# A change to a kernel

A Trainium2 kernel in raw Bass. Each change is traced through the code before it is run; then its result is given, and at the end why.

## The inputs

From the reference program:

~~~python
kernel_name = 'mk_macaron_d1_jaxref_r8_f9e9f6'
_drawn_inputs = setup_inputs
def setup_inputs(seed: int=0):
    np.random.seed(seed)
    _w = jnp.asarray
    def _L0_attn_setup():
        import jax, jax.numpy as jnp
        import numpy as np
        B, S, E = (4, 256, 128)
        HIDDEN = 128
        HEADS = 16
        key = jax.random.key(seed)
        k0, k1, k2, k3, k4 = jax.random.split(key, 5)
        inputs = jax.random.normal(k0, (B, S, E), dtype=jnp.float32)
        W_qkv = jax.random.normal(k1, (E, 3 * HIDDEN), dtype=jnp.float32) * 0.02
        b_qkv = jnp.zeros((3 * HIDDEN,), dtype=jnp.float32)
        W_out = jax.random.normal(k2, (HIDDEN, HIDDEN), dtype=jnp.float32) * 0.02
        b_out = jnp.zeros((HIDDEN,), dtype=jnp.float32)
        return {'inputs': inputs, 'W_qkv': W_qkv, 'b_qkv': b_qkv, 'W_out': W_out, 'b_out': b_out}
    _L0_attn_in = _L0_attn_setup()
    def _L0_ffn_setup():
        import jax, jax.numpy as jnp
        import numpy as np
        HIDDEN = 128
        MOE_FF = 64
        SHARED_FF = 352
        NUM_EXPERTS = 16
        TOP_K = 2
        NORM_TOPK = True
        key = jax.random.key(seed)
        ks = jax.random.split(key, 8)
        s = 0.02
        return {'layer_input': jax.random.normal(ks[0], (1, 256, HIDDEN), dtype=jnp.float32), 'gate_w': jax.random.normal(ks[1], (NUM_EXPERTS, HIDDEN), dtype=jnp.float32) * s, 'w_gate_up': jax.random.normal(ks[2], (NUM_EXPERTS, HIDDEN, 2 * MOE_FF), dtype=jnp.float32) * s, 'w_down': jax.random.normal(ks[3], (NUM_EXPERTS, MOE_FF, HIDDEN), dtype=jnp.float32) * s, 'shared_w_gate': jax.random.normal(ks[4], (SHARED_FF, HIDDEN), dtype=jnp.float32) * s, 'shared_w_up': jax.random.normal(ks[5], (SHARED_FF, HIDDEN), dtype=jnp.float32) * s, 'shared_w_down': jax.random.normal(ks[6], (HIDDEN, SHARED_FF), dtype=jnp.float32) * s, 'shared_gate_w': jax.random.normal(ks[7], (1, HIDDEN), dtype=jnp.float32) * s}
    _L0_ffn_in = _L0_ffn_setup()
    _d = {'L0_attn_inputs': _L0_attn_in['inputs'], 'L0_attn_W_qkv': _L0_attn_in['W_qkv'], 'L0_attn_b_qkv': _L0_attn_in['b_qkv'], 'L0_attn_W_out': _L0_attn_in['W_out'], 'L0_attn_b_out': _L0_attn_in['b_out'], 'L0_ffn_gate_w': _L0_ffn_in['gate_w'], 'L0_ffn_w_gate_up': _L0_ffn_in['w_gate_up'], 'L0_ffn_w_down': _L0_ffn_in['w_down'], 'L0_ffn_shared_w_gate': _L0_ffn_in['shared_w_gate'], 'L0_ffn_shared_w_up': _L0_ffn_in['shared_w_up'], 'L0_ffn_shared_w_down': _L0_ffn_in['shared_w_down'], 'L0_ffn_shared_gate_w': _L0_ffn_in['shared_gate_w']}
    _x0 = _d['L0_attn_inputs']
    _d['L0_attn_inputs'] = jax.random.normal(jax.random.fold_in(jax.random.key(seed), 1), (16, 256, 128), dtype=_x0.dtype)
    del _x0
    return _d
def setup_inputs(seed=0):
    import zlib
    import numpy as np
    out = dict(_drawn_inputs(seed))
    spreads = {'L0_attn_b_qkv': (0.0, 0.8), 'L0_attn_b_out': (0.0, 0.1)}
    factors = {'L0_attn_W_qkv': 7.103,
     'L0_attn_W_out': 6.207,
     'L0_ffn_gate_w': 8.0,
     'L0_ffn_w_gate_up': 8.0,
     'L0_ffn_w_down': 8.0,
     'L0_ffn_shared_w_gate': 8.0,
     'L0_ffn_shared_w_up': 8.0,
     'L0_ffn_shared_w_down': 8.0,
     'L0_ffn_shared_gate_w': 8.0}
    for name, (base, spread) in spreads.items():
        noise = np.random.default_rng([zlib.crc32(name.encode()), seed]).standard_normal(out[name].shape)
        drawn = base * np.exp(spread * noise) if base else spread * noise
        out[name] = jnp.asarray(drawn.astype(out[name].dtype))
    for name, factor in factors.items():
        out[name] = (out[name] * factor).astype(out[name].dtype)
    return out
~~~

## The kernel

This version passes the check below. Parts that the changes do not touch are left out, as marked.

~~~python
from contextlib import ExitStack
import concourse.bass as bass
from concourse import mybir
F32 = mybir.dt.float32
F32R = mybir.dt.float32r
U32 = mybir.dt.uint32
ALU = mybir.AluOpType
ACT = mybir.ActivationFunctionType
AX = mybir.AxisListType
P = 128
BATCH, SEQ, D = 16, 256, 128
TOK = BATCH * SEQ
NT = TOK // P
BT = 4
BLK = BT * P
NBLK = TOK // BLK
EXPERTS, FF, SHARED = 16, 64, 352
NPAIR = EXPERTS * FF // P
NSH = -(-SHARED // P)
NC = NPAIR + NSH
NR = 18
GATE = EXPERTS
EPS = 1e-5
SCALE = (2 * D) ** -0.5
NEG = -(2.0 ** 127)
NJ, DH = 16, 8
HT = 16
KD, KM = 3 * DH, 3 * DH + 2
RG = 32
VC = DH + 1
CW = 3 * P
OR = 0
OC = NR
OG, OU, OD = 0, P, 2 * P
OQ = OC + NC * CW
OK, OV, OO = OQ + P, OQ + 2 * P, OQ + 3 * P
WC = OO + P
PIECES = ((0, OC), (OC, OC + CW), (OC + CW, OC + 3 * CW), (OC + 3 * CW, OC + 7 * CW), (OC + 7 * CW, OQ), (OQ, WC))
PIECE_OF_CHUNK = {0: 1, 1: 2, 3: 3, 7: 4}
PH = NBLK * NC
LAG = 4
NA, NH, NSG = 4, 4, 3
NX = 3
HS = 128
LB = 15
LP = LB + 5
NRING = 12
NPR = 4
SP0 = 3 * P
OUT_T = (61, 62, 65, 69)
# ... lines 51 to 61 stand in the diff
            return ctx.enter_context(nc.sbuf_tensor(name, shape, dt))
        def sem(name):
            return ctx.enter_context(nc.semaphore(name))
        def dram(name, shape):
            return nc.dram_tensor(name, shape, F32, kind="Internal").ap()
        ps = ctx.enter_context(nc.psum_tensor("ps", [P, 8 * BLK], F32))
        def bank(i):
            return ps[:, i * BLK:(i + 1) * BLK]
        G, H, Y, T, R, X = (0, 1), (2, 3), bank(4), bank(5), bank(6), bank(7)
        O = X
        x = sb("x", [P, NT, D])
        wh, wl = sb("wh", [P, WC], F32R), sb("wl", [P, WC], F32R)
        ident, iota = sb("ident", [P, P]), sb("iota", [P, BT * EXPERTS])
        identr = sb("identr", [P, P], F32R)
        mask_raw, maskr = sb("mask_raw", [P, 4 * P]), sb("maskr", [P, 4 * P], F32R)
        ones = sb("ones", [P, P], F32R)
        bo_raw, bo_h, bo_l = sb("bo_raw", [P, P]), sb("bo_h", [P, P], F32R), sb("bo_l", [P, P], F32R)
        bq, bk, bv = sb("bq", [P, 1]), sb("bk", [P, 1]), sb("bv", [P, 1])
        half = sb("half", [P, BT])
        spare = sb("spare", [P, 1])
        spare2 = sb("spare2", [1, 4])
        xh, xl = sb("xh", [P, NX, BLK], F32R), sb("xl", [P, NX, BLK], F32R)
        cq = sb("cq", [P, 2 * 9 * BLK])
        C = cq[:, :].rearrange("p (s c n) -> p s c n", s=2, c=9)
        stage = (cq[:, 0:2 * 2048].rearrange("p (q j t) -> p q j t", q=2, j=NJ),
                 cq[:, 10 * BLK:10 * BLK + 2 * 2048].rearrange("p (q j t) -> p q j t", q=2, j=NJ))
        with ExitStack() as early:
            raw = early.enter_context(nc.sbuf_tensor("raw", [P, WC], F32))
        qo, ko = sb("qo", [P, NRING, SEQ], F32R), sb("ko", [P, NRING, SEQ], F32R)
        with ExitStack() as early:
            act = early.enter_context(nc.sbuf_tensor("act", [P, NA, BLK], F32))
            ah = early.enter_context(nc.sbuf_tensor("ah", [P, NH, BLK], F32R))
            al = early.enter_context(nc.sbuf_tensor("al", [P, NH, BLK], F32R))
        prob = sb("prob", [P, NPR, 12, P])
        with ExitStack() as early:
            xh2, xl2, qh, ql, kh, kl = [early.enter_context(nc.sbuf_tensor(k, [P, BLK], F32R)) for k in (
                "xh2", "xl2", "qh", "ql", "kh", "kl")]
            vt = early.enter_context(nc.sbuf_tensor("vt", [P, 8, 64], F32))
        ot0, sat, rs_b = sb("ot0", [P, NJ, P]), sb("sat", [P, BLK]), sb("rs_b", [P, BLK])
        after = sb("after", [P, BLK])
        with ExitStack() as early:
            sg = early.enter_context(nc.sbuf_tensor("sg", [P, NSG, BLK], F32))
            y_sb = early.enter_context(nc.sbuf_tensor("y_sb", [P, BLK], F32))
        ot = (sb("ot1", [P, NJ, P]), ot0)
        xn, xn2 = sb("xn", [P, BT, P]), sb("xn2", [P, BT, P])
        comb, combT = sb("comb", [P, BT, NR]), sb("combT", [NR, BLK])
        stats, mv = sb("stats", [P, BT, 6]), sb("mv", [P, BT, 2])
        stats2, mv2 = sb("stats2", [P, BT, 6]), sb("mv2", [P, BT, 2])
        veps, nmean, rstd, nmr = [sb(k, [P, BT]) for k in ("veps", "nmean", "rstd", "nmr")]
        veps2, nmean2, rstd2, nmr2 = [sb(k, [P, BT]) for k in ("veps2", "nmean2", "rstd2", "nmr2")]
        gap, th = sb("gap", [P, BT, 2]), sb("th", [P, BT, 2])
        tidx = sb("tidx", [P, BT, 8], U32)
        lgs = sb("lgs", [P, BT * NR])
        scr = sb("scr", [P, 196])
        top, wgt, com2 = sb("top", [P, BT, 8]), sb("wgt", [P, BT, 2]), sb("com2", [P, BT, EXPERTS])
        plus = sb("plus", [P, 1])
        sah, sal = sb("sah", [P, BLK], F32R), sb("sal", [P, BLK], F32R)
        sums = sb("sums", [P, 64])
        vsb = sb("vsb", [P, 3, VC, 64])
        rm, rm3 = sb("rm", [P, 2, 32]), sb("rm3", [P, 2, 16, 3])
        mh, ml = sb("mh", [32, 2, P], F32R), sb("ml", [32, 2, P], F32R)
        c_d = dram("c_d", (2 * NBLK, NR, BLK))
        q_d, k_d = dram("q_d", (NBLK, NJ, KD, BLK)), dram("k_d", (NBLK, NJ, KD, BLK))
        v_d = dram("v_d", (NBLK, 8, D, 64))
        s_d = dram("s_d", (NBLK, DH, NJ * BLK))
        r_d = dram("r_d", (NBLK, NJ, BLK))
        w_ld, w_hi = [sem(f"w_ld{i}") for i in range(6)], sem("w_hi")
        w_lo = [sem(f"w_lo{i}") for i in range(6)]
        x_ld = [sem(f"x_ld{i}") for i in range(4)]
        c_ld, i_ld, k_ld = sem("c_ld"), sem("i_ld"), sem("k_ld")
        pre, onz, bias_ok, zo, msk, bo_ok = sem("pre"), sem("onz"), sem("bias_ok"), sem("zo"), sem("msk"), sem("bo_ok")
        g_up, h_up, silu, prod, scaled, hi, lo, down = [sem(k) for k in (
            "g_up", "h_up", "silu", "prod", "scaled", "hi", "lo", "down")]
        yc, yt, xup, osem = sem("yc"), sem("yt"), sem("xup"), sem("osem")
        st, ag, ve, rs, nm, xnd, xt, xhd, xld = [sem(k) for k in (
            "st", "ag", "ve", "rs", "nm", "xnd", "xt", "xhd", "xld")]
        lgp, tp, gapd, ti, tanh, thd, ohd, cmd, cbd, ct, cTd = [sem(k) for k in (
            "lgp", "tp", "gapd", "ti", "tanh", "thd", "ohd", "cmd", "cbd", "ct", "cTd")]
        lgd, sec = sem("lgd"), sem("sec")
        c_wr, c_rd = sem("c_wr"), (sem("c_rd0"), sem("c_rd1"))
        st2, ag2, ve2, rs2, nm2, xnd2, xt2, xhd2, xld2 = [sem(k) for k in (
            "st2", "ag2", "ve2", "rs2", "nm2", "xnd2", "xt2", "xhd2", "xld2")]
        qp, kp, vp, qhd, khd, qld, kld, vhd = [sem(k) for k in (
            "qp", "kp", "vp", "qhd", "khd", "qld", "kld", "vhd")]
        q_wr, k_wr, v_wr = sem("q_wr"), sem("k_wr"), sem("v_wr")
        l_qk, l_v = (sem("l_qk0"), sem("l_qk1")), [sem(f"l_v{i}") for i in range(3)]
        qcp, kcp = sem("qcp"), sem("kcp")
        sn, fd, rmd, sc, ex, cz, pv, on = [sem(k) for k in ("sn", "fd", "rmd", "sc", "ex", "cz", "pv", "on")]
        mhd, mld, mr = sem("mhd"), sem("mld"), (sem("mr0"), sem("mr1"))
# ... lines 151 to 157 stand in the diff
        def xblk(r):
            k = (r % NBLK) * BT
            return x[:, k:k + BT, :]
        def dve_stats_tile(e, r, t):
            if r < NBLK:
                i = min(r, 2) if r < 4 else 3
                e.wait_ge(x_ld[i], 16)
            elif r - NBLK < NOUT:
                e.wait_ge(xup2, BT * (r - NBLK) + t + 1)
            else:
                e.wait_ge(xup2, BT * NOUT)
                e.wait_ge(xq, r - NBLK - NOUT + 1)
            if r and t == 0:
                e.wait_ge(ag, r)
            ins = e.bn_stats(stats[:, t, :], xtile(r, t))
            if t == BT - 1:
                ins.then_inc(st, 1)
        def dve_stats(e, r):
            for t in range(BT):
                dve_stats_tile(e, r, t)
        def dve_aggr(e, r):
            e.wait_ge(st, r + 1)
            if r:
                e.wait_ge(ve, r)
            e.memset(spare[:, :], 0.0)
            for t in range(BT):
                ins = e.bn_aggr(mv[:, t, :], stats[:, t, :])
            ins.then_inc(ag, 1)
        def pool_rstd(e, r):
            e.wait_ge(ag, r + 1)
            if r:
                e.wait_ge(xnd, r)
            e.tensor_scalar(veps[:, :], mv[:, :, 1], EPS, None, ALU.add)
            e.tensor_scalar(nmean[:, :], mv[:, :, 0], -1.0, None, ALU.mult).then_inc(ve, 1)
            e.wait_ge(ve, r + 1)
            e.tensor_tensor(rstd[:, :], veps[:, :], half[:, :], ALU.pow).then_inc(rs, 1)
            e.wait_ge(rs, r + 1)
            e.tensor_tensor(nmr[:, :], nmean[:, :], rstd[:, :], ALU.mult).then_inc(nm, 1)
        def act_xn_tile(e, r, t):
            if t == 0:
                e.wait_ge(nm, r + 1)
                if r:
                    e.wait_ge(xt, r)
            ins = e.activation(xn[:, t, :], xtile(r, t), ACT.Identity, bias=nmr[:, t:t + 1], scale=rstd[:, t:t + 1])
            if t == BT - 1:
                ins.then_inc(xnd, 1)
        def act_xn(e, r):
            for t in range(BT):
                act_xn_tile(e, r, t)
        def pe_xt(e, r):
            e.wait_ge(xnd, r + 1)
            if r == 0:
                e.wait_ge(i_ld, 16)
            elif r < 4 or r >= NBLK:
                e.wait_ge(xld, r)
            else:
                e.wait_ge(vhd, r - 3)
            if r == NBLK + 2:
                e.wait_ge(on, 32)
            for t in range(BT):
                ins = e.transpose(X[:, t * P:(t + 1) * P], xn[:, t, :], ident[:, :])
            ins.then_inc(xt, 1)
        def act_xh(e, r):
            e.wait_ge(xt, r + 1)
            if r >= NX:
                e.wait_ge(h_up, NC * (r - NX + 1))
                e.wait_ge(lgp, r - NX + 1)
            e.activation(xh[:, r % NX, :], X, ACT.Copy).then_inc(xhd, 1)
# ... lines 226 to 238 stand in the diff
                e.wait_ge(w_lo[0], 1)
            if r:
# ... lines 241 to 247 stand in the diff
            one1, one2, com1 = [s[:, i * 64:(i + 1) * 64].rearrange("p (t n) -> p t n", n=EXPERTS) for i in range(3)]
            return one1, one2, com1, s[:, 192:196].rearrange("p (t n) -> p t n", n=1)
        def dve_logits(e, r):
            e.wait_ge(lgp, r + 1)
            e.tensor_copy(lgs[:, :], R[:, 0:BT * NR]).then_inc(lgd, 1)
        def dve_top_tile(e, r, t):
            if t == 0:
                e.wait_ge(lgd, r + 1)
                if r:
                    e.wait_ge(thd, r)
                e.tensor_copy(gap[:, :, 1:2], lg[:, :, GATE:GATE + 1])
            ins = e.max(top[:, t, :], lg[:, t, 0:EXPERTS])
            if t == BT - 1:
                ins.then_inc(tp, 1)
        def dve_top(e, r):
            for t in range(BT):
                dve_top_tile(e, r, t)
        def dve_index_tile(e, r, t):
            _, _, _, second = parts(r)
            if t == 0:
                e.wait_ge(tp, r + 1)
                e.tensor_copy(second, top[:, :, 1:2]).then_inc(sec, 1)
            ins = e.max_index(tidx[:, t, :], top[:, t, :], lg[:, t, 0:EXPERTS])
            if t == BT - 1:
                ins.then_inc(ti, 1)
                e.wait_ge(sec, r + 1)
                e.tensor_tensor(gap[:, :, 0:1], top[:, :, 0:1], second, ALU.subtract).then_inc(gapd, 1)
        def dve_index(e, r):
            for t in range(BT):
                dve_index_tile(e, r, t)
        def act_tanh(e, r):
            e.wait_ge(gapd, r + 1)
            if r:
                e.wait_ge(cmd, r)
                e.wait_ge(ct, r)
            else:
                e.wait_ge(zo, 1)
            e.activation(th[:, :, :], gap[:, :, :], ACT.Tanh, scale=0.5).then_inc(thd, 1)
            e.wait_ge(thd, r + 1)
# ... lines 287 to 299 stand in the diff
            e.wait_ge(tanh, r + 1)
            e.tensor_tensor(com1, one1, wgt[:, :, 0:1].to_broadcast([P, BT, EXPERTS]), ALU.mult)
            e.tensor_tensor(com2[:, :, :], one2, wgt[:, :, 1:2].to_broadcast([P, BT, EXPERTS]), ALU.mult).then_inc(cmd, 1)
        def combined(e, r):
            _, _, com1, _ = parts(r)
            e.wait_ge(cmd, r + 1)
            e.tensor_tensor(comb[:, :, 0:EXPERTS], com1, com2[:, :, :], ALU.add).then_inc(cbd, 1)
        def pe_ct(e, r):
            e.wait_ge(cbd, r + 1)
            if r:
                e.wait_ge(cTd, r)
            if r == NBLK + 2:
                e.wait_ge(xq, 1)
            elif r >= 3:
                e.wait_ge(xup, r - 2)
            for t in range(BT):
                ins = e.transpose(T[0:NR, t * P:(t + 1) * P], comb[:, t, :], ident[:, :])
            ins.then_inc(ct, 1)
        def act_ct(e, r):
            e.wait_ge(ct, r + 1)
            if r:
                e.wait_ge(c_wr, 16 * r)
            e.activation(combT[:, :], T[0:NR, :], ACT.Copy).then_inc(cTd, 1)
        def sp_c_write(e, r):
            e.wait_ge(cTd, r + 1)
            e.dma_start(c_d[r], combT[:, :]).then_inc(c_wr, 16)
        def sp_c_read(e, r):
            e.wait_ge(c_wr, 16 * (r + 1))
            if r == NBLK:
                e.wait_ge(qcp, 28)
                e.wait_ge(kcp, 28)
            elif r == NBLK + 1:
                e.wait_ge(qcp, 32)
                e.wait_ge(kcp, 32)
            elif r >= 2:
                e.wait_ge(scaled, NC * (r - 1))
            s = r % 2
            for h in range(2):
                e.dma_start(C[h * FF:(h + 1) * FF, s, 0:NPAIR, :],
                            c_d[r, 0:EXPERTS, :].rearrange("(c h) n -> h c n", h=2)[h].partition_broadcast(FF)).then_inc(c_rd[s], 16)
            e.dma_start(C[:, s, NPAIR, :], c_d[r, GATE, :].partition_broadcast(P)).then_inc(c_rd[s], 16)
        def three(e, o, w0, a_hi, a_lo, first, last):
            e.matmul(o, wh[:, w0:w0 + P], a_hi, start=first, stop=False)
            e.matmul(o, wl[:, w0:w0 + P], a_hi, start=False, stop=False)
            return e.matmul(o, wh[:, w0:w0 + P], a_lo, start=False, stop=last)
        def pe_gate(e, n):
            b, c = n // NC, n % NC
            w0 = OC + c * CW
            if c == 0:
                e.wait_ge(xld, b + 1)
# ... lines 350 to 355 left out
            three(e, bank(G[n % 2]), w0 + OG, xh[:, b % NX, :], xl[:, b % NX, :], True, True).then_inc(g_up, 1)
        def pe_hidden(e, n):
# ... lines 358 to 363 left out
            three(e, bank(H[n % 2]), w0 + OU, xh[:, b % NX, :], xl[:, b % NX, :], True, True).then_inc(h_up, 1)
# ... lines 365 to 367 left out
        def pe_down(e, n):
            b, c = n // NC, n % NC
            e.wait_ge(lo, n + 1)
            if c == 0:
                if b:
                    e.wait_ge(yc, b)
                if b == NBLK:
                    e.wait_ge(ex, 4 * 64)
# ... lines 376 to 383 left out
        def act_hi(e, n):
# ... lines 385 to 387 left out
            e.activation(ah[:, n % NH, :], act[:, n % NA, :], ACT.Copy).then_inc(hi, 1)
# ... lines 389 to 403 left out
        def pool_lo(e, n):
# ... lines 405 to 407 left out
            e.tensor_tensor(al[:, n % NH, :], act[:, n % NA, :], ah[:, n % NH, :].bitcast(F32), ALU.subtract).then_inc(lo, 1)
        def act_y(e, b):
# ... lines 410 to 412 left out
            e.activation(y_sb[:, :], Y, ACT.Copy).then_inc(yc, 1)
        def pe_y(e, b):
            e.wait_ge(yc, b + 1)
            e.wait_ge(cTd, min(b + 3, NBLK) if b < NBLK else min(b + 3, 2 * NBLK))
            if b >= NBLK:
                e.wait_ge(xq, min(b - NBLK + 2, NBLK - NOUT))
# ... lines 419 to 456 left out
        def pe_xt2(e, b):
            e.wait_ge(xnd2, b + 1)
            e.wait_ge(xld, min(b + 4, NBLK))
# ... lines 460 to 464 left out
        def act_xh2(e, b):
# ... lines 466 to 468 left out
            e.activation(xh2[:, :], X, ACT.Copy).then_inc(xhd2, 1)
        def dve_xl2(e, b):
            e.wait_ge(xhd2, b + 1)
            e.tensor_tensor(xl2[:, :], X, xh2[:, :].bitcast(F32), ALU.subtract).then_inc(xld2, 1)
# ... lines 473 to 477 left out
        def pe_k(e, b):
# ... lines 479 to 481 left out
            three(e, R, OK, xh2[:, :], xl2[:, :], True, True).then_inc(kp, 1)
# ... lines 483 to 492 left out
        def dve_ql(e, b):
            e.wait_ge(qhd, b + 1)
            e.scalar_tensor_tensor(ql[:, :], X, bq[:, 0:1], qh[:, :].bitcast(F32), ALU.add, ALU.subtract).then_inc(qld, 1)
        def act_kh(e, b):
# ... lines 497 to 499 left out
            e.activation(kh[:, :], R, ACT.Identity, bias=bk[:, 0:1]).then_inc(khd, 1)
        def dve_kl(e, b):
            e.wait_ge(khd, b + 1)
            e.scalar_tensor_tensor(kl[:, :], R, bk[:, 0:1], kh[:, :].bitcast(F32), ALU.add, ALU.subtract).then_inc(kld, 1)
# ... lines 504 to 530 left out
        def sp_v_read(e, b):
# ... lines 532 to 534 left out
            else:
                e.wait_ge(vone, 1)
            e.dma_start(vsb[:, b % 3, 0:DH, :], v_d[b].rearrange("t (j e) n -> (t j) e n", e=DH)).then_inc(l_v[b % 3], 16)
        def act_q_order(e, k):
# ... lines 539 to 544 left out
            if k >= 6:
                e.wait_ge(sc, 8 * (k - 5))
            u, t0 = (2 * k) % NRING, (k % 4) * 2 * HT
            e.activation(qo[:, u:u + 2, :].rearrange("p u (b j t) -> p (u b) j t", b=2, t=8),
                         stage[b % 2][:, 0, :, t0:t0 + 2 * HT].rearrange("p j (k t) -> p k j t", t=8), ACT.Copy).then_inc(qcp, 1)
        def pool_k_order(e, k):
# ... lines 551 to 555 left out
            if k >= 6:
                e.wait_ge(sc, 8 * (k - 5))
# ... lines 558 to 565 left out
        def pe_scores(e, a):
# ... lines 567 to 571 left out
            for i in range(2):
                r = slice(RG * (g0 + i), RG * (g0 + i) + KD)
                e.matmul(bank(g0 + i)[:, P:3 * P], qo[r, s, P:2 * P], ko[r, s, :], start=False, stop=True,
                         skip_group_check=True, tile_position=(RG * (g0 + i), 0))
            for i in range(2):
                r = slice(RG * (g0 + i), RG * (g0 + i) + KD)
# ... lines 578 to 593 left out
        def dve_ml(e, q, o):
            e.wait_ge(mhd, q + 1)
            e.tensor_tensor(ml[:, q % 2, :], o[0:32, :], mh[:, q % 2, :].bitcast(F32), ALU.subtract).then_inc(mld, 1)
# ... lines 597 to 600 left out
        def pe_weight_mask(e, b):
            k = 2 * b
            if k >= 3:
                e.wait_ge(ex, k - 2)
            e.matmul(bank(4 + k % 3)[:, 0:2 * P], identr[:, :], maskr[:, 2 * P:4 * P], start=True, stop=False, skip_group_check=True)
        def pe_weights(e, b):
# ... lines 607 to 611 left out
            for i in range(2):
                k, r = 2 * b + i, slice(RG * (g0 + i), RG * (g0 + i) + KM)
                if k >= 3 and g0 + i:
                    e.wait_ge(ex, k - 2)
# ... lines 616 to 618 left out
            for i in range(2):
                k, r = 2 * b + i, slice(RG * (g0 + i), RG * (g0 + i) + KM)
                e.matmul(bank(4 + k % 3)[:, P:2 * P], ko[r, s, P:2 * P], qo[r, s, P:2 * P], start=(g0 + i > 0), stop=True,
                         skip_group_check=True, tile_position=(RG * (g0 + i), 0)).then_inc(sc, 1)
        def weights_of(v, g):
            return prob[:, v % NPR, 9:12, :] if g == 0 else prob[:, v % NPR, g - 1:g + 6:3, :]
        def act_exp(e, k):
            v, g = k // 4, k % 4
            e.wait_ge(sc, k + 1)
# ... lines 628 to 632 left out
            e.activation(weights_of(v, g), bank(4 + k % 3)[:, 0:3 * P].rearrange("p (c n) -> p c n", c=3), ACT.Exp).then_inc(ex, 1)
        def pool_causal(e, v):
            e.wait_ge(ex, 4 * v + 4)
# ... lines 636 to 687 left out
        def sp_r_read(e, b):
# ... lines 689 to 691 left out
            e.dma_start(rs_b[:, :], r_d[b].unsqueeze(1).to_broadcast([NJ, DH, BLK])).then_inc(r_rd, 16)
        def pool_norm(e, b):
            e.wait_ge(r_rd, 16 * (b + 1))
            e.wait_ge(a_rd, 16 * (b + 1))
            e.tensor_tensor(sat[:, :], sat[:, :], rs_b[:, :], ALU.mult).then_inc(nmd, 1)
        def act_sah(e, b):
            e.wait_ge(nmd, b + 1)
            if b:
                e.wait_ge(op, out_tiles(b))
            e.activation(sah[:, :], sat[:, :], ACT.Copy).then_inc(sahd, 1)
        def pool_sal(e, b):
            e.wait_ge(sahd, b + 1)
            e.tensor_tensor(sal[:, :], sat[:, :], sah[:, :].bitcast(F32), ALU.subtract).then_inc(sald, 1)
        def out_tiles(b):
            return 4 * min(b, NOUT) + max(b - NOUT, 0)
        def pe_out_tile(e, o, b, t):
            if t == 0:
                e.wait_ge(sald, b + 1)
                if b == 0:
                    e.wait_ge(bo_ok, 1)
            cut = slice(t * P, (t + 1) * P)
            e.matmul(o, ones[:, :], bo_h[:, :], start=True, stop=False)
            e.matmul(o, ones[:, :], bo_l[:, :], start=False, stop=False)
            e.matmul(o, sah[:, cut], wh[:, OO:OO + P], start=False, stop=False)
            e.matmul(o, sah[:, cut], wl[:, OO:OO + P], start=False, stop=False)
            return e.matmul(o, sal[:, cut], wh[:, OO:OO + P], start=False, stop=True)
        def dve_out_tile(e, o, b, t):
            return e.tensor_tensor(xtile(b, t), o, xtile(b, t), ALU.add)
        def pe_out_block(e, b):
            if b == NOUT:
                e.wait_ge(ex, 256)
            else:
                e.wait_ge(cTd, NBLK + b - NOUT + 2)
            for t in range(BT):
                ins = pe_out_tile(e, T[:, t * P:(t + 1) * P], b, t)
            ins.then_inc(op, 1)
        def dve_out_block(e, b):
            e.wait_ge(op, out_tiles(b + 1))
            e.tensor_tensor(xblk(b), T.rearrange("p (t d) -> p t d", d=P), xblk(b), ALU.add).then_inc(xq, 1)
        def spare_op(t):
            if t % 8 == 2 and t >= 10:
                return "max", (t - 10) // 8, 0
            for b in range(NOUT):
                if t - 16 * b in OUT_T:
                    return "out", b, OUT_T.index(t - 16 * b)
# ... lines 737 to 744 stand in the diff
        def spare_place(t):
            return bank(2 * (t % 2))[:, SP0:SP0 + P]
        def ring_place(t):
            return bank(4 + 2 * (t - LB) % 3)[:, SP0:SP0 + P]
        def pe_spare(e, t):
            what, b, k = spare_op(t)
            o = spare_place(t)
            if what == "max":
                e.wait_ge(rmd, b + 1)
                ins = e.transpose(o[0:32, :], rm[:, b % 2, :], ident[:, :])
                if t > HS:
                    ins.then_inc(sn, 1)
            if what == "out":
                pe_out_tile(e, o, b, k).then_inc(op, 1)
            if what == "xt":
                if k == 0:
                    e.wait_ge(xnd, b + 1)
                ins = e.transpose(o, xn[:, k, :], ident[:, :])
# ... lines 763 to 776 stand in the diff
                if k == BT - 1:
                    ins.then_inc(ct, 1)
        def dve_spare(e, t):
            what, b, k = spare_op(t)
            o, cut = spare_place(t), slice(k * P, (k + 1) * P)
            if what == "max":
                dve_mh(e, b, o)
                dve_ml(e, b, o)
            if what == "out":
                e.tensor_tensor(xtile(b, k), o, xtile(b, k), ALU.add).then_inc(xup2, 1)
            if what == "xt":
                e.tensor_copy(xh[:, b % NX, cut], o).then_inc(xhd if k == BT - 1 else xht, 1)
                if k == BT - 1:
# ... lines 790 to 809 stand in the diff
            e.matmul(o, identr[:, :], maskr[:, :], start=True, stop=True)
        TEND = 2 * 63 + LP + 4
        def leads(n):
            b = n // NC
            return b + 2 if (b + 2) // NBLK == b // NBLK else None
        with nc.Block() as block:
            @block.tensor
            def _(e):
                def moe_step(n):
                    m, s = n // PH, n % PH
                    b, c = n // NC, n % NC
                    lead = leads(n)
                    if m == 0 or s >= 2:
                        pe_up(e, n)
                    if s >= LAG:
                        pe_down(e, n - LAG)
                    if c == 0 and s and b + 1 < (m + 1) * NBLK:
                        pe_ct(e, b + 1)
                    if m == 0 and b >= 2:
                        if c == 1:
                            pe_q(e, b - 2)
                        if c == 2:
                            pe_k(e, b - 2)
                        if c == 3:
                            pe_v(e, b - 2)
                    if m == 1 and b < NBLK + 4 and c == 2:
                        pe_out_block(e, b - NBLK + NOUT)
                    if c == 5:
                        if b % NBLK:
                            pe_y(e, b - 1)
                        if lead:
                            pe_xt(e, lead)
                    if c == 7 and lead:
                        pe_logits(e, lead)
                    if m == 0 and c == 10 and b >= 1:
                        pe_xt2(e, b - 1)
                pe_xt(e, 0)
                pe_logits(e, 0)
                pe_xt(e, 1)
                pe_up(e, 0)
                pe_ct(e, 0)
                pe_logits(e, 1)
# ... lines 852 to 855 left out
                for t in range(TEND):
# ... lines 857 to 878 left out
                    if t == LB:
                        pe_k(e, NBLK - 1)
                        e.wait_ge(xup, NBLK)
                    if t == LB + 1:
# ... lines 883 to 890 left out
                    if 0 <= t - LB < HS and (t - LB) % 2 == 0:
                        pe_weight_mask(e, t - LB)
                    if t < HS:
                        pe_scores(e, t)
                    if 0 <= t - LB < HS:
                        pe_ring_spare(e, t)
                        pe_weights(e, t - LB)
# ... lines 898 to 917 left out
            def _(e):
                for i, (lo_t, hi_t) in enumerate(((0, 4), (4, 8), (8, 16), (16, 32))):
                    e.dma_start(x[:, lo_t:hi_t, :], x_in[lo_t * P:hi_t * P, :].rearrange("(t p) d -> p t d", p=P)).then_inc(x_ld[i], 16)
                def w_part(i):
                    cut = slice(*PIECES[i])
                    e.wait_ge(w_ld[i], 16)
                    if i < 5:
                        e.activation(wh[:, cut], raw[:, cut], ACT.Copy).then_inc(w_hi, 1)
                    else:
                        e.activation(wh[:, OQ:OK], raw[:, OQ:OK], ACT.Copy, scale=SCALE)
                        e.activation(wh[:, OK:], raw[:, OK:], ACT.Copy).then_inc(w_hi, 1)
                def consts():
                    e.wait_ge(c_ld, 16 * 5)
                    e.activation(bq[:, :], bq[:, :], ACT.Copy, scale=SCALE).then_inc(bias_ok, 1)
                    e.activation(maskr[:, :], mask_raw[:, :], ACT.Copy).then_inc(msk, 1)
                    e.activation(identr[:, :], ident[:, :], ACT.Copy).then_inc(msk, 1)
                    e.activation(bo_h[:, :], bo_raw[:, :], ACT.Copy).then_inc(bo_ok, 1)
# ... lines 935 to 989 left out
                for t in range(TEND):
# ... lines 991 to 1006 left out
                    for r in range(2):
                        if 0 <= t - XN_T[r] < BT:
                            act_xn_tile(e, NBLK + r, t - XN_T[r])
                        if t == TH_T[r]:
# ... lines 1011 to 1014 left out
                    if 0 <= t - LB < HS:
                        act_ring_spare(e, t)
                        act_exp(e, 2 * (t - LB))
                        act_exp(e, 2 * (t - LB) + 1)
# ... lines 1019 to 1028 left out
            def _(e):
                def w_part(i):
                    cut = slice(*PIECES[i])
                    e.wait_ge(w_hi, i + 1)
                    if i < 5:
                        e.tensor_tensor(wl[:, cut], raw[:, cut], wh[:, cut].bitcast(F32), ALU.subtract).then_inc(w_lo[i], 1)
                    else:
                        e.scalar_tensor_tensor(wl[:, OQ:OK], raw[:, OQ:OK], SCALE, wh[:, OQ:OK].bitcast(F32), ALU.mult, ALU.subtract)
                        e.tensor_tensor(wl[:, OK:], raw[:, OK:], wh[:, OK:].bitcast(F32), ALU.subtract).then_inc(w_lo[i], 1)
                def moe_step(n):
# ... lines 1039 to 1047 left out
                    if n == 8:
                        w_part(5)
                        e.wait_ge(bo_ok, 1)
                        e.tensor_tensor(bo_l[:, :], bo_raw[:, :], bo_h[:, :].bitcast(F32), ALU.subtract).then_inc(bo_ok, 1)
# ... lines 1052 to 1064 left out
                    if lead:
# ... lines 1066 to 1076 left out
                        if c == 9:
                            dve_onehot(e, lead)
# ... lines 1079 to 1086 left out
                def route(r):
# ... lines 1088 to 1090 left out
                    dve_onehot(e, r)
# ... lines 1092 to 1108 left out
                for t in range(TEND):
                    if t == 1:
                        e.wait_ge(scaled, PH)
                        e.memset(stage[1][:, 1, :, :], 1.0).then_inc(onz, 1)
                        dve_xl2(e, NBLK - 2)
                    if t == 4:
                        dve_ql(e, NBLK - 2)
                    if t == 5:
                        dve_kl(e, NBLK - 2)
                    if t == 7:
                        dve_v(e, NBLK - 2)
                    if t == 8:
                        dve_x(e, NBLK - 1)
                        dve_stats2(e, NBLK - 1)
                    if t == 9:
                        dve_aggr2(e, NBLK - 1)
                    if t == 13:
                        dve_xl2(e, NBLK - 1)
                    if t == 15:
                        dve_ql(e, NBLK - 1)
                    if t == 16:
                        dve_kl(e, NBLK - 1)
                    if t == 17:
                        dve_v(e, NBLK - 1)
                    if t >= LP + 3 and (t - LP - 3) % 4 == 0 and (t - LP - 3) // 4 < 32:
                        dve_ot(e, (t - LP - 3) // 4)
                    if t % 8 == 0 and 0 < t <= HS:
                        dve_pairs(e, t // 8 - 1)
                    if t < HS:
                        e.wait_ge(sn, t + 1)
                        dve_spare(e, t)
                        dve_max(e, t).then_inc(fd, 1)
                    if t == HS + 2:
                        e.wait_ge(sn, HS + 1)
                        dve_spare(e, t)
                    for b in range(7):
                        if t == 16 * b + 41:
                            dve_recip(e, b)
                    for r in range(2):
                        if t in ST_T[r]:
                            dve_stats_tile(e, NBLK + r, ST_T[r].index(t))
                        if t == AG_T[r]:
                            dve_aggr(e, NBLK + r)
                        if 0 <= t - TP_T[r] < BT:
# ... lines 1153 to 1160 stand in the diff
            @block.gpsimd
            def _(e):
                def moe_step(n):
                    m, s = n // PH, n % PH
                    b, c = n // NC, n % NC
                    if n == PH - 2:
                        pool_k_order(e, 0)
                    if s >= 2:
                        pool_lo(e, n - 2)
                    if n == 3:
                        cut = slice(*PIECES[4])
                        e.wait_ge(w_hi, 5)
                        e.tensor_tensor(wl[:, cut], raw[:, cut], wh[:, cut].bitcast(F32), ALU.subtract).then_inc(w_lo[4], 1)
                    if c == 2 and leads(n):
                        pool_rstd(e, leads(n))
                    if m == 0 and b >= 1 and c == 8:
                        pool_rstd2(e, b - 1)
                    if n == 7 * NC + 1:
                        e.wait_ge(scaled, 7 * NC)
                        e.memset(stage[0][:, 1, :, :], 1.0).then_inc(onz, 1)
                    if n in (PH + 6, PH + NC + 6, PH + 2 * NC + 6):
                        pool_sal(e, b - NBLK + 5)
                    if n in (PH + 8, PH + NC + 8):
                        pool_norm(e, b - NBLK + 6)
                e.memset(half[:, :], -0.5).then_inc(pre, 1)
                e.memset(plus[:, :], 0.5).then_inc(pre, 1)
                e.memset(ones[:, :].bitcast(F32), 0.0).then_inc(pre, 1)
                e.wait_ge(pre, 3)
                e.memset(ones[0:1, :].bitcast(F32), 1.0).then_inc(pre, 1)
                pool_rstd(e, 0)
                e.memset(vsb[:, :, :, :], 1.0).then_inc(vone, 1)
                pool_rstd(e, 1)
                for n in range(PH):
                    moe_step(n)
                pool_lo(e, PH - 2)
                pool_lo(e, PH - 1)
                pool_k_order(e, 1)
                pool_k_order(e, 2)
                pool_k_order(e, 3)
                pool_rstd2(e, NBLK - 1)
                pool_k_order(e, 4)
                pool_k_order(e, 5)
                for v in range(64):
# ... lines 1204 to 1210 left out
                    for r in range(2):
                        if v == RS_U[r]:
                            pool_rstd(e, NBLK + r)
                        if v == WG_U[r]:
# ... lines 1215 to 1221 left out
            def _(e):
                def w_load(i):
                    cut = slice(*PIECES[i])
                    e.dma_start(raw[:, cut], w_in[:, cut]).then_inc(w_ld[i], 16)
# ... lines 1226 to 1228 left out
                e.dma_start(iota[:, :], iota_in).then_inc(k_ld, 16)
# ... lines 1230 to 1254 left out
                for t in range(TEND + 12):
# ... lines 1256 to 1286 left out
                    if t == CT_T[0][3] + 2:
# ... lines 1288 to 1290 left out
                    if t == CT_T[1][3] + 2:
# ... lines 1292 to 1306 left out
def kernel(**inputs):
# ... lines 1308 to 1324 left out
    w = _np.concatenate([
        f["ffn_gate_w"].T, f["ffn_shared_gate_w"].T, _np.zeros((D, NR - GATE - 1), _np.float32),
# ... lines 1327 to 1332 left out
    arrays = {
        "x": f["attn_inputs"].reshape(TOK, D), "w": w, "bq": b3[0].reshape(D, 1), "bk": b3[1].reshape(D, 1),
        "bv": b3[2].reshape(D, 1), "bout": bout, "ident": _np.eye(P, dtype=_np.float32),
        "mask": _np.concatenate([late, late, late.T, late.T], axis=1), "iota": _np.tile(_np.arange(EXPERTS, dtype=_np.float32), (P, BT)),
# ... lines 1337 to 1344 left out
~~~

## The check

Each version is built for the chip and then run in the instruction-level simulator with its race detector on. The run must end, and the outputs must be finite and agree with the reference within bounds. A version can fail by a data race, a semaphore race, a deadlock, NaN or inf, wrong values, a read of memory that it has not written, or a refusal by the build. The simulator fills memory that was never written with NaN and refuses most reads of bytes that still belong to an earlier tile.

## Change 1, to the kernel above

~~~diff
--- before.py
+++ after.py
@@ -51,11 +51,12 @@
 NOUT = 4
 STAGE_T = (10, 13, 14, 15, 16, 17, 21, 22)
 ST_T = ((62, 65, 68, 70), (80, 81, 85, 90))
-AG_T, XN_T, TP_T, IX_T, OH_T, TH_T = (76, 92), (80, 96), (98, 114), (103, 118), (108, 124), (108, 123)
-XT_T = ((84, 86, 88, 92), (100, 102, 104, 108))
-LG_T = (96, 112)
-CT_T = ((116, 118, 120, 124), (132, 134, 136, 140))
-RS_U, WG_U = (31, 39), (48, 55)
+AG_T, XN_T, TP_T, IX_T, TH_T = (76, 93), (82, 98), (101, 116), (105, 120), (110, 125)
+XT_T = ((86, 88, 92, 96), (102, 104, 108, 112))
+LG_T = ((90, 92, 94, 98), (106, 108, 112, 114))
+OH_T = ((109, 110), (124, 125))
+CT_T = ((118, 120, 122, 124), (132, 134, 136, 140))
+RS_U, WG_U = (30, 38), (48, 55)
 def layer(nc, x_in, w_in, bq_in, bk_in, bv_in, bout_in, ident_in, mask_in, iota_in, out):
     with ExitStack() as ctx:
         def sb(name, shape, dt=F32):
@@ -151,7 +152,7 @@
         s_wr = (sem("s_wr0"), sem("s_wr1"))
         s_rd, rcd, r_wr, r_rd, a_rd, nmd, sahd, sald = [sem(k) for k in (
             "s_rd", "rcd", "r_wr", "r_rd", "a_rd", "nmd", "sahd", "sald")]
-        op, xup2, xq, xht, vone = [sem(k) for k in ("op", "xup2", "xq", "xht", "vone")]
+        op, xup2, xq, xht, xlt, lgt, vone = [sem(k) for k in ("op", "xup2", "xq", "xht", "xlt", "lgt", "vone")]
         def xtile(r, t):
             k = (r % NBLK) * BT + t
             return x[:, k, :]
@@ -226,13 +227,11 @@
         def dve_xl(e, r):
             e.wait_ge(xhd, r + 1)
             e.tensor_tensor(xl[:, r % NX, :], X, xh[:, r % NX, :].bitcast(F32), ALU.subtract).then_inc(xld, 1)
-        def logits(e, o, r):
-            for t in range(BT):
-                cut, ot_ = slice(t * P, (t + 1) * P), o[:, t * NR:(t + 1) * NR]
-                e.matmul(ot_, xh[:, r % NX, cut], wh[:, 0:NR], start=True, stop=False)
-                e.matmul(ot_, xl[:, r % NX, cut], wh[:, 0:NR], start=False, stop=False)
-                ins = e.matmul(ot_, xh[:, r % NX, cut], wl[:, 0:NR], start=False, stop=True)
-            return ins
+        def logits_tile(e, o, r, t):
+            cut = slice(t * P, (t + 1) * P)
+            e.matmul(o, xh[:, r % NX, cut], wh[:, 0:NR], start=True, stop=False)
+            e.matmul(o, xl[:, r % NX, cut], wh[:, 0:NR], start=False, stop=False)
+            return e.matmul(o, xh[:, r % NX, cut], wl[:, 0:NR], start=False, stop=True)
         def pe_logits(e, r):
             e.wait_ge(xld, r + 1)
             if r == 0:
@@ -241,7 +240,9 @@
                 e.wait_ge(cbd, r)
             if 4 <= r < NBLK:
                 e.wait_ge(kld, r - 3)
-            logits(e, R, r).then_inc(lgp, 1)
+            for t in range(BT):
+                ins = logits_tile(e, R[:, t * NR:(t + 1) * NR], r, t)
+            ins.then_inc(lgp, 1)
         lg = lgs[:, :].rearrange("p (t n) -> p t n", n=NR)
         def parts(r):
             s = scr if NBLK <= r < NBLK + 2 else R[:, P:P + 196]
@@ -287,13 +288,16 @@
             e.activation(wgt[:, :, 0:1], th[:, :, 0:1], ACT.Identity, scale=0.5, bias=plus[:, 0:1])
             e.activation(wgt[:, :, 1:2], th[:, :, 0:1], ACT.Identity, scale=-0.5, bias=plus[:, 0:1])
             e.activation(comb[:, :, GATE:GATE + 1], th[:, :, 1:2], ACT.Identity, scale=0.5, bias=plus[:, 0:1]).then_inc(tanh, 1)
+        def dve_onehot_of(e, r, k):
+            io = iota[:, :].rearrange("p (t n) -> p t n", n=EXPERTS)
+            if k == 0:
+                e.wait_ge(ti, r + 1)
+            ins = e.tensor_tensor(parts(r)[k], io, tidx[:, :, k:k + 1].to_broadcast([P, BT, EXPERTS]), ALU.is_equal)
+            if k == 1:
+                ins.then_inc(ohd, 1)
         def dve_onehot(e, r):
-            one1, one2, _, _ = parts(r)
-            e.wait_ge(ti, r + 1)
-            io = iota[:, :].rearrange("p (t n) -> p t n", n=EXPERTS)
-            for one, k in ((one1, 0), (one2, 1)):
-                ins = e.tensor_tensor(one, io, tidx[:, :, k:k + 1].to_broadcast([P, BT, EXPERTS]), ALU.is_equal)
-            ins.then_inc(ohd, 1)
+            for k in range(2):
+                dve_onehot_of(e, r, k)
         def weighted(e, r):
             one1, one2, com1, _ = parts(r)
             e.wait_ge(ohd, r + 1)
@@ -737,8 +741,11 @@
             for r in range(2):
                 if t in XT_T[r]:
                     return "xt", NBLK + r, XT_T[r].index(t)
-                if t == LG_T[r]:
-                    return "logits", NBLK + r, 0
+            return None, 0, 0
+        def ring_op(t):
+            for r in range(2):
+                if t in LG_T[r]:
+                    return "logits", NBLK + r, LG_T[r].index(t)
                 if t in CT_T[r]:
                     return "ct", NBLK + r, CT_T[r].index(t)
             return None, 0, 0
@@ -763,14 +770,17 @@
                 if k == BT - 1:
                     ins.then_inc(xt, 1)
         def pe_ring_spare(e, t):
-            what, b, k = spare_op(t)
+            what, b, k = ring_op(t)
             o = ring_place(t)
-            if what in ("logits", "ct"):
+            if what == "logits":
                 e.wait_ge(ex, 2 * (t - LB) - 2)
-            if what == "logits":
-                e.wait_ge(xld, b + 1)
-                logits(e, o, b).then_inc(lgp, 1)
+                if k == BT - 1:
+                    e.wait_ge(xld, b + 1)
+                else:
+                    e.wait_ge(xlt, 3 * (b - NBLK) + k + 1)
+                logits_tile(e, o[:, 0:NR], b, k).then_inc(lgp if k == BT - 1 else lgt, 1)
             if what == "ct":
+                e.wait_ge(ex, 2 * (t - LB) - 2)
                 if k == 0:
                     e.wait_ge(cbd, b + 1)
                 ins = e.transpose(o[0:NR, :], comb[:, k, :], ident[:, :])
@@ -790,20 +800,24 @@
                     e.wait_ge(xhd, b + 1)
                 else:
                     e.wait_ge(xht, 3 * (b - NBLK) + k + 1)
-                ins = e.tensor_tensor(xl[:, b % NX, cut], o, xh[:, b % NX, cut].bitcast(F32), ALU.subtract)
+                e.tensor_tensor(xl[:, b % NX, cut], o, xh[:, b % NX, cut].bitcast(F32), ALU.subtract).then_inc(xld if k == BT - 1 else xlt, 1)
+        def act_ring_spare(e, t):
+            what, b, k = ring_op(t)
+            o = ring_place(t)
+            if what == "logits":
                 if k == BT - 1:
-                    ins.then_inc(xld, 1)
-        def act_ring_spare(e, t):
-            what, b, k = spare_op(t)
-            o, cut = ring_place(t), slice(k * P, (k + 1) * P)
-            if what in ("logits", "ct"):
+                    e.wait_ge(lgp, b + 1)
+                else:
+                    e.wait_ge(lgt, 3 * (b - NBLK) + k + 1)
                 e.wait_ge(sc, 2 * (t - LB) + 1)
-            if what == "logits":
-                e.activation(lgs[:, :], o[:, 0:BT * NR], ACT.Copy).then_inc(lgd, 1)
+                ins = e.activation(lgs[:, k * NR:(k + 1) * NR], o[:, 0:NR], ACT.Copy)
+                if k == BT - 1:
+                    ins.then_inc(lgd, 1)
             if what == "ct":
+                e.wait_ge(sc, 2 * (t - LB) + 1)
                 if k == 0:
                     e.wait_ge(c_wr, 16 * b)
-                ins = e.activation(combT[:, cut], o[0:NR, :], ACT.Copy)
+                ins = e.activation(combT[:, k * P:(k + 1) * P], o[0:NR, :], ACT.Copy)
                 if k == BT - 1:
                     ins.then_inc(cTd, 1)
         def pe_keep_clock(e, o):
@@ -1153,8 +1167,8 @@
                             dve_top_tile(e, NBLK + r, t - TP_T[r])
                         if 0 <= t - IX_T[r] < BT:
                             dve_index_tile(e, NBLK + r, t - IX_T[r])
-                        if t == OH_T[r]:
-                            dve_onehot(e, NBLK + r)
+                        if t in OH_T[r]:
+                            dve_onehot_of(e, NBLK + r, OH_T[r].index(t))
                 for n in range(PH, 2 * PH):
                     moe_step(n)
                 dve_x(e, 2 * NBLK - 1)
~~~

### Trace

1. Hunks in order.
 - Schedule constants: `AG_T`, `XN_T`, `TP_T`, `IX_T`, `TH_T`, `XT_T`, `CT_T` and `RS_U` move. `LG_T` becomes four times per round and `OH_T` two.
 - New semaphores `xlt`, `lgt`.
 - `logits` becomes `logits_tile`; `pe_logits` loops over it into `R`.
 - `dve_onehot` is split into `dve_onehot_of(k)`.
 - `logits` and `ct` leave `spare_op` for a new `ring_op`.
 - `pe_ring_spare` issues one logits tile into columns 384:402 of a bank of 4..6.
 - `dve_spare` increments `xlt` or `xld` per tile.
 - `act_ring_spare` copies one 18-column tile into `lgs`.
 - The DVE loop calls `dve_onehot_of`.

2. Timetable collisions. "max" sits at 10, 18, ..., 130. "out" sits at 61, 62, 65, 69 plus 16b for b = 0..3. `XT_T` is 86, 88, 92, 96 and 102, 104, 108, 112; none is 2 mod 8 and none is an out time. `LG_T` 90, 98, 106, 114 coincide with "max" and 94 with "out", but these are now separate functions and banks: `spare_place` is bank 0 or 2, `ring_place` is bank 4, 5 or 6. `LG_T` and `CT_T` share no time. Nothing is dropped.

3. PSUM in the ring banks. Could a tile's `start=True` destroy an open group? All `LG_T` are even, so t-LB is odd, and `pe_weight_mask` runs only for even t-LB. At t=90, b=75, k=150: bank 4. Its previous user is k=147, and `e.wait_ge(ex, 2 * (t - LB) - 2)` waits for 148, so exp 147 has finished. The three matmuls finish their group before `pe_weights`, which clears bits and not data, as the Trainium skill states for `first_mm`. The ACT copy waits `sc` at 151, after PE has finished k=150 in that bank. The next writer, k=153, is behind `ex` 151, which ACT gives after its copy. Closed.

4. Counts of the new semaphores. For r=16, `xlt` reaches 1, 2, 3 at DVE times 86, 88, 92, and `xld` reaches 17 at 96. PE waits `3 * (b - NBLK) + k + 1`: 1, 2, 3 at 90, 92, 94, then `xld` 17 at 98. For r=17, 4, 5, 6 come at 102, 104, 108 and `xld` 18 at 112; PE needs them at 106, 108, 112 and 114. `lgt` goes 1..6 by PE, read by ACT with the same formula; `lgp` rises once per round. Each has one producer, whose increments come in program order. The tile's `xh` write is already waited for by DVE before its `xl` write. No wait is short.

5. Statistics and xn. `AG_T[0]`=76 precedes Pool v=30, whose causal wait is `ex` 124, reached at ACT t=76. ACT xn at 82..85 waits `nm` 17, and PE transposes at 86 wait `xnd`. For r=17, the aggregate at 93 needs `ve` 17, which is Pool v=30; Pool v=38 then waits `ag` 18. ACT at 98 waits `xt` 17, given by PE at 96. Every producer stands earlier in the timetable than its consumer, so no cycle appears.

6. One-hot, tanh and transposes. Index r=16 runs 105..108, one-hot 109 and 110, with `ohd` on k=1; tanh at ACT 110 waits `gapd`, issued at DVE 108. For r=17: index 120..123, one-hot 124 and 125, tanh 125. Is `scr` overwritten at 124 before round 16's weighted sum has read it? PE's transpose at 118 waits `cbd` 17, which comes after weighted and combined; DVE at 124 waits `sn` 125 from PE beyond that. Ordered. tanh r=17 waits `ct` 17, from PE at 124: met.

7. `lgs`, a single buffer used by both rounds. Writers: ACT at 90, 92, 94, 98 for r=16, and at 106, 108, 112, 114 for r=17. Readers for r=16: `e.max(top[:, t, :], lg[:, t, 0:EXPERTS])` at DVE 101..104, and `e.max_index(tidx[:, t, :], top[:, t, :], lg[:, t, 0:EXPERTS])` at DVE 105..108. RAW: `lgd` rises on ACT's fourth copy and DVE waits it at 101. That direction holds.

8. WAR on `lgs`: does round 17's tile 0 copy at ACT 106 follow round 16's index of tile 0 at DVE 105? The copy has two waits, `lgt` 4 and `sc` 183, both from PE at t=106. PE's own tile waits `xlt` 4 (DVE 102) and `ex` 180. `pe_scores(106)` has its wait lines left out; banks 0 and 1, double-buffered with 2 and 3, need `fd` 105, the maximum of t=104. Even the strongest possible one there is `fd` 106, since `dve_max(106)` itself needs `sn` 107 from these scores.

9. In the DVE loop, `dve_max(e, t).then_inc(fd, 1)` precedes `dve_index_tile` of the same t. So `fd` 106 is raised before the index of tile 0 is issued at t=105. The first `fd` value that covers that read is 107, available to PE scores only at t=107 or 108. Thus the score handshake cannot order the ACT write at 106 after the DVE read.

10. Other paths to that write. The "max" transpose at 106 waits `rmd` 13, from pairs at DVE 104. The weights at t=106 use maxima of earlier groups (scores 88..95, spare t=98). `dve_ot` runs at 103 and next at 107; 103 is before the index. tanh on ACT waits `gapd` 17, which would cover all four reads, but stands at ACT 110, after both the 106 and 108 copies. Index tiles 0..2 carry no increment; `ti` comes on tile 3. No printed wait orders tile 0.

11. Remaining tiles. Tile 1 is read at DVE 106 after `dve_max(106)` and rewritten by ACT at 108; double-buffered scores 108 would show only `fd` 107, raised before that read, so it is exposed too. Tiles 2 and 3, rewritten at 112 and 114, follow ACT's tanh at 110, which waits `gapd` 17. Those are safe. In the earlier timetable the sole copy at 112 came well after index 103..106. The engines run their own instruction streams in parallel and meet only through semaphores, as the Trainium skill's architecture page says.

12. Weighing. New semaphore counts, PSUM reuse and operands hold. The unordered pair is ACT's `lgs[:, k * NR:(k + 1) * NR]` at t=106 (and 108) against DVE's `max_index` of round 16 on the same columns. Some ACT, PE and Pool lines are left out, so an extra wait there remains possible, but the printed ones leave the overlap open. The forecast is a data race on `lgs`.

Verdict before the run: it fails with a data race (chance of passing: 27 in 100).

### Result

The version failed with a data race.

~~~text
RaceCondition: Single-core race (core 0)
WRITE(lgs) without proper synchronization with prior op READ(lgs) which is DVE instruction #731, but this WRITE is only synchronized with DVE instructions through #726.
Prior Instruction I-9383 : DVE MaxIndex out=[dt.uint32@tidx_set:[[32, 128], [1, 8]]] in=[dt.float32@top_set:[[32, 128], [1, 8]], dt.float32@lgs_set:[[72, 128], [1, 16]]] 
Current Instruction I-6955 : ACT Activation wait:S[sc]>=183 out=[dt.float32@lgs_set:[[72, 128], [1, 18]]] in=[dt.float32@ps_set+3456:[[4096, 128], [1, 18]], 0, 1, 0] func=ActivationFunctionType.Copy 
~~~

## Trying a fix

Step 10 found it: the printed ACT copy (18 columns, `sc` 183) starts round 17 at t=106 without awaiting round 16's `max_index`. It needs `ti` 17; awaited at 106, that deadlocks through `ex`, PE and DVE 108, so the copies must also move later.

~~~diff
--- before.py
+++ after.py
@@ -54,5 +54,5 @@
 AG_T, XN_T, TP_T, IX_T, TH_T = (76, 93), (82, 98), (101, 116), (105, 120), (110, 125)
 XT_T = ((86, 88, 92, 96), (102, 104, 108, 112))
-LG_T = ((90, 92, 94, 98), (106, 108, 112, 114))
+LG_T = ((90, 92, 94, 98), (108, 110, 112, 114))
 OH_T = ((109, 110), (124, 125))
 CT_T = ((118, 120, 122, 124), (132, 134, 136, 140))
@@ -810,4 +810,6 @@
                 else:
                     e.wait_ge(lgt, 3 * (b - NBLK) + k + 1)
+                if k == 0:
+                    e.wait_ge(ti, b)
                 e.wait_ge(sc, 2 * (t - LB) + 1)
                 ins = e.activation(lgs[:, k * NR:(k + 1) * NR], o[:, 0:NR], ACT.Copy)
~~~

`ti` 17 rises on the last index tile, so the wait covers all four reads before tile 0 is rewritten. At ACT 108 `ex` already stands at 186; PE weights 107 and 108 need at most 185, so DVE 108 can finish. Times stay even and free of `CT_T`; `xlt` and `xld` counts still arrive in time. The risks are a left-out wait tying PE or DVE 108 to ACT, and a second hidden race. Chance of passing: 83 in 100.

The patched version passed the check.

The pass confirms the wait on round 8's index with the moved copies; the patched version was not run on a chip. No run tested either hunk alone, nor the claimed deadlock. The patch cures the fault, giving up the slots at 106 and 108 for tiles 0 and 1. "must also move later" holds for `ti` and for any other count first raised at DVE 108: by the printed lines, a count per index tile would let the copies stay where they were. "round 17", "round 16's": 9 and 8; "`ti` 17": 9.

## Why change 1 failed

The deciding rule is the code's missing wait. In the earlier kernel the whole-row copy at 112 followed tanh at 108 on ACT, which had waited `gapd` from DVE 106. A chip could be harmed too: the Trainium skill's architecture page calls unsynced concurrent access a real hazard, and `tidx` could be computed from round 9's logits. Not run.

The trace in hindsight. The forecast was right. Steps 8 to 10 decided it and name the reported pair.

The round numbers are wrong: `NBLK` is 4096/512 = 8, so the rounds are 8 and 9. False words:
- 4: "r=16", "r=17": 8 and 9; "`xld` reaches 17", "`xld` 17", "`xld` 18": 9, 9 and 10.
- 5: "r=17", "`nm` 17", "`ve` 17", "`xt` 17": 9 each; "`ag` 18": 10.
- 6: "r=16", "round 16's": 8; "r=17", "`cbd` 17", "`ct` 17": 9 each.
- 7: "r=16", "r=17": 8 and 9.
- 8: "round 17's tile 0", "round 16's index": rounds 9 and 8.
- 10 and 11: "`gapd` 17": 9.
- 12: "round 16": 8.

Which wait covers which access, and the finding, are unaffected.

Step 7's list of readers leaves out the copy of the gate columns of `lg` into `gap` at DVE 101; it stands before the index reads on the same engine, so the finding does not change.

Steps 8 and 11 assumed double buffering in left-out lines of `pe_scores`. The result settles that no left-out wait orders tile 0. Tile 1's overlap is likely, not run alone; the wait in the patched version, which stands before tile 0's copy on ACT, covers it too.

To carry over. When a copy into a buffer shared by successive rounds is moved earlier, whole or split into tiles, check that each copy still comes after a wait that covers, directly or through another engine, the previous round's last read of the bytes it writes. A wait that stood before the old copy may now stand after the new one.
